# A change to a kernel

A Trainium2 kernel in raw Bass. Each change is traced through the code before it is run; then its result is given, and at the end why.

## The inputs

From the reference program:

~~~python
kernel_name = 'mk_metaformer_d1_conv_nchw128_r4_4e395d'
_drawn_inputs = setup_inputs
def setup_inputs(seed: int=0):
    np.random.seed(seed)
    _w = jnp.asarray
    def _rec_inputs():
        import jax
        import jax.numpy as jnp
        _gk = jax.random.key(seed)
        x = -7.109e-05 + 0.9999 * jax.random.normal(jax.random.fold_in(_gk, 1), (8, 32, 64, 64), jnp.float32)
        return x
    x = _rec_inputs()
    def _L0_conv_setup():
        import jax, jax.numpy as jnp
        import numpy as np
        HEADS = 4
        WS = 8
        EPS = 1e-06
        key = jax.random.key(seed)
        k1, k2, k3 = jax.random.split(key, 3)
        B, C, H, W = (8, 32, 64, 64)
        x = jax.random.normal(k1, (B, C, H, W), dtype=jnp.float32)
        norm_w = jnp.ones((C,), dtype=jnp.float32)
        norm_b = jnp.zeros((C,), dtype=jnp.float32)
        qkv_w = jax.random.normal(k2, (3 * C, C), dtype=jnp.float32) * C ** (-0.5)
        qkv_b = jnp.zeros((3 * C,), dtype=jnp.float32)
        proj_w = jax.random.normal(k3, (C, C), dtype=jnp.float32) * C ** (-0.5)
        proj_b = jnp.zeros((C,), dtype=jnp.float32)
        return {'x': x, 'norm_w': norm_w, 'norm_b': norm_b, 'qkv_w': qkv_w, 'qkv_b': qkv_b, 'proj_w': proj_w, 'proj_b': proj_b}
    _L0_conv_all = _L0_conv_setup()
    _L0_conv_in = {k: v for k, v in _L0_conv_all.items() if k in ('norm_w', 'norm_b', 'qkv_w', 'qkv_b', 'proj_w', 'proj_b')}
    del _L0_conv_all
    def _L0_ffn_setup():
        import jax, jax.numpy as jnp
        import numpy as np
        B, N, D, C, E, K = (8, 2048, 32, 32, 8, 2)
        key = jax.random.key(seed)
        k0, k1, k2 = jax.random.split(key, 3)
        x = jax.random.normal(k0, (B, N, D), dtype=jnp.float32)
        router_w = jax.random.normal(k1, (D, E), dtype=jnp.float32) * 0.05
        router_b = jnp.zeros((E,), dtype=jnp.float32)
        expert_w = jax.random.normal(k2, (E, D, C), dtype=jnp.float32) * (1.0 / np.sqrt(D))
        expert_b = jnp.zeros((E, C), dtype=jnp.float32)
        return {'x': x, 'router_w': router_w, 'router_b': router_b, 'expert_w': expert_w, 'expert_b': expert_b}
    _L0_ffn_all = _L0_ffn_setup()
    _L0_ffn_in = {k: v for k, v in _L0_ffn_all.items() if k in ('router_w', 'router_b', 'expert_w', 'expert_b')}
    del _L0_ffn_all
    return {'x': x, 'L0_conv_norm_w': _L0_conv_in['norm_w'], 'L0_conv_norm_b': _L0_conv_in['norm_b'], 'L0_conv_qkv_w': _L0_conv_in['qkv_w'], 'L0_conv_qkv_b': _L0_conv_in['qkv_b'], 'L0_conv_proj_w': _L0_conv_in['proj_w'], 'L0_conv_proj_b': _L0_conv_in['proj_b'], 'L0_ffn_router_w': _L0_ffn_in['router_w'], 'L0_ffn_router_b': _L0_ffn_in['router_b'], 'L0_ffn_expert_w': _L0_ffn_in['expert_w'], 'L0_ffn_expert_b': _L0_ffn_in['expert_b']}
def setup_inputs(seed=0):
    import zlib
    import numpy as np
    out = dict(_drawn_inputs(seed))
    spreads = {'L0_conv_norm_w': (1.0, 0.2),
     'L0_conv_norm_b': (0.0, 0.1),
     'L0_conv_qkv_b': (0.0, 0.1),
     'L0_conv_proj_b': (0.0, 0.1),
     'L0_ffn_router_b': (0.0, 0.1),
     'L0_ffn_expert_b': (0.0, 0.1)}
    factors = {}
    for name, (base, spread) in spreads.items():
        noise = np.random.default_rng([zlib.crc32(name.encode()), seed]).standard_normal(out[name].shape)
        drawn = base * np.exp(spread * noise) if base else spread * noise
        out[name] = jnp.asarray(drawn.astype(out[name].dtype))
    for name, factor in factors.items():
        out[name] = (out[name] * factor).astype(out[name].dtype)
    return out
~~~

## The kernel

This version passes the check below. Parts that the changes do not touch are left out, as marked.

~~~python
from contextlib import ExitStack
import concourse.bass as bass
from concourse import mybir
B, C, H, W = 8, 32, 64, 64
HEADS, WS, E = 4, 8, 8
D = C // HEADS
TOK = WS * WS
NW = W // WS
P = 128
IMG = P // C
GROUPS = B // IMG
CHUNK = WS * W
BANDS = H // WS
CHUNKS = GROUPS * BANDS
QUAD = 4
QUADS = CHUNKS // QUAD
PAIRS = IMG // 2
HALVES = HEADS // 2
SPLITS = 3
SCALE = float(D) ** -0.5
# ... lines 21 to 31 stand in the diff
ALU = mybir.AluOpType
ACT = mybir.ActivationFunctionType
AX = mybir.AxisListType
def metaformer_block(nc, io):
    x_v = io["x"].rearrange("(g b) c y x -> g (b c) (y x)", b=IMG)
    out_v = io["out"].rearrange("(g b) c (n y) x -> (b c) g n (y x)", b=IMG, y=WS)
    with ExitStack() as ctx:
        def sb(name, shape, dt=F32):
            return ctx.enter_context(nc.sbuf_tensor(name, shape, dt))
        def sem(name):
            return ctx.enter_context(nc.semaphore(name))
        stage = sb("stage", [P, CHUNKS * CHUNK])
# ... lines 44 to 56 stand in the diff
        squares = sb("squares", [P, QUAD, CHUNK])
        probs = sb("probs", [P, 4, CHUNK])
        scaled = [(shifted if k < IMG else probs)[:, k % IMG, :] for k in range(2 * IMG)]
        std = sb("std", [P, PIECE])
        rstd = sb("rstd", [P, PIECE])
        rstd_first = sb("rstd_first", [P, QUADS, PIECE])
        stats = sb("stats", [P, CHUNKS, 6])
# ... lines 64 to 70 left out
        neg_max = sb("neg_max", [P, 4, 2 * PAIRS * HEADS])
        gate_copy = [q_sb, k_sb]
        o_tok = sb("o_tok", [P, 2, 16, 32])
        o_rden = sb("o_rden", [P, 2, 32])
        o_norm = sb("o_norm", [P, 2, 8, 32])
# ... lines 76 to 81 left out
        weights = sb("weights_sb", [P, io["weights"].shape[1]])
        const, at = {}, 0
        for n, dims in WEIGHTS:
            cols = dims[0] * (dims[1] if len(dims) > 1 else 1)
            const[n] = weights[:, at:at + cols]
            if len(dims) > 1:
                const[n] = const[n].rearrange("p (a n) -> p a n", a=dims[0])
            at += cols
            if n == "c_eps":
                first_cols = at
        gate_in = out_sb[:, :, :].rearrange("p u n -> p (u n)")
        gate_sel = sb("gate_sel_sb", [P, 2 * IMG * P], BF16)
        qb_scaled = sb("qb_scaled", [P, 1])
        proj_bias = sb("proj_bias", [P, 1])
# ... lines 96 to 103 stand in the diff
        fold = sb("fold", [P, P])
        last_rows = sb("last_rows", [P, 1])
        psum = ctx.enter_context(nc.psum_tensor("psum", [P, 8, 512], F32))
        bank = [psum[:, i, :] for i in range(8)]
        SHARED, OUT_BANK, TURN_BANKS = 0, 1, (6, 7)
        score_banks = psum[:, 2:6, :]
        x_loaded = [sem(f"x_loaded{q}") for q in range(QUADS)]
        x_start_loaded = sem("x_start_loaded")
        first_loaded = sem("first_loaded")
        weights_loaded = sem("weights_loaded")
        gate_in_loaded = sem("gate_in_loaded")
        filled = sem("filled")
        x_win_ready = sem("x_win_ready")
# ... lines 117 to 119 left out
        ln1, ln2 = norm_sems("ln1"), norm_sems("ln2")
# ... lines 121 to 129 left out
        const_step = sem("const_step")
# ... lines 131 to 140 left out
        score_ps = sem("score_ps")
        max_done = sem("max_done")
# ... lines 143 to 147 left out
        o_recip = sem("o_recip")
        o_normed = sem("o_normed")
        o_back = sem("o_back")
        proj_ps = sem("proj_ps")
        x2_done = sem("x2_done")
        logits_ps = sem("logits_ps")
        gate_step = sem("gate_step")
# ... lines 155 to 161 stand in the diff
        pool_scaled = sem("pool_scaled")
        y_step = sem("y_step")
        summed = sem("summed")
        stored = sem("stored")
# ... lines 166 to 180 stand in the diff
                sp.dma_start(stage[:, q * QUAD * CHUNK + skip:(q + 1) * QUAD * CHUNK],
                             x_v[q // per, :, (q % per) * QUAD * CHUNK + skip:(q % per + 1) * QUAD * CHUNK]
                             ).then_inc(x_loaded[q], 16)
            def move_gates(ats):
                for j, at in enumerate(ats):
# ... lines 186 to 214 stand in the diff
            pool.sem_inc(pool_scaled, PS)
            for t in (mean_flat[:, :], ident_pad[:, :], bias_sel[:, :, :, :].rearrange("p e i c -> p (e i c)")):
                pool.memset(t, 0.0).then_inc(zeroed, 1)
            pool.memset(v_flat, 0.0).then_inc(filled, 1)
            pool.wait_ge(filled, 1)
            for b in range(2):
                pool.memset(v_cols[b * 64:b * 64 + 64, :, :, b, 1, :].rearrange("p u g d -> p (u g) d"),
                            1.0).then_inc(filled, 1)
                pool.wait_ge(filled, 2 + b)
            pool.wait_ge(x_start_loaded, 16)
            for q in range(QUADS):
                pool.wait_ge(x_loaded[q], 16)
                with pool.Fori(q * QUAD, (q + 1) * QUAD) as c:
                    pool.tensor_copy(
                        x_win[:, bass.ds(c * CHUNK, CHUNK)].rearrange("p (win y x) -> p win y x", win=NW, y=WS),
# ... lines 230 to 245 stand in the diff
                                   ALU.mult).then_inc(pool_scaled, 1)
            def store(quad, half, j):
                c = quad * (2 * QUAD) + (half * QUAD + j)
                pool.wait_ge(summed, c + (1 + SUM))
                pool.dma_start(out_v[:, bass.ds(quad, 1), half * QUAD + j, :].rearrange("p a n -> p (a n)"),
                               out_sb[:, j % 2, :]).then_inc(stored, 16)
# ... lines 252 to 263 stand in the diff
                        scale(i * 2 + u, j, 0)
                        if j >= 1:
                            store(i, u, j - 1)
                        scale(i * 2 + u, j, 1)
                        if j >= 1:
# ... lines 269 to 276 stand in the diff
            return slice(0, CHUNK) if half is None else slice(half * CHUNK // 2, (half + 1) * CHUNK // 2)
        def centre(pe, sems, quad, j, source, half=None, banks=(0, 1)):
            c = quad * QUAD + j
            if half != 1:
                pe.wait_ge(sems["squared"], c + (1 + XC - len(banks)))
            one = nc.tensor.matmul(bank[banks[j % len(banks)]][:, cols(half)], const["c_centre"][:, :], source(c, half),
                                   start=True, stop=True)
            if half != 0:
                one.then_inc(sems["centred_ps"], 1)
        def variances(pe, sems, quad, at=2, pieces=range(PIECES)):
            if pieces[0] == 0:
                pe.wait_ge(sems["std_ready"], quad + ONE)
                pe.wait_ge(sems["squared"], quad * QUAD + (QUAD + XC))
            for r in pieces:
                for j in range(QUAD):
                    last = nc.tensor.matmul(bank[at][32 * j:32 * j + 32, 0:PIECE], mean_pieces[r],
                                            squares[:, j, r * PIECE:r * PIECE + PIECE],
                                            start=(r == 0), stop=(r == PIECES - 1), skip_group_check=True)
            if pieces[-1] == PIECES - 1:
                last.then_inc(sems["var_ps"], 1)
        def spread(pe, sems, quad, js, banks, source, pieces=range(PIECES)):
            if pieces[0] == 0:
                pe.wait_ge(sems["rstd_ready"], quad + (1 + ONE))
                pe.wait_ge(sems["normed"], quad * QUAD + (js[-1] + 1 + NORMED - len(banks)))
# ... lines 301 to 307 left out
        def square(act, sems, quad, j, target, banks=(0, 1)):
            c = quad * QUAD + j
            centred = bank[banks[j % len(banks)]]
            act.wait_ge(sems["centred_ps"], c + 1)
            nc.scalar.activation(target[:, bass.ds(c * CHUNK, CHUNK)], centred[:, :], ACT.Copy)
            if j == 0:
                act.wait_ge(sems["var_ps"], quad + ONE)
            nc.scalar.activation(squares[:, j, :], centred[:, :], ACT.Square).then_inc(sems["squared"], 1)
        def deviations(act, sems, quad, eps, at=2):
            act.wait_ge(sems["var_ps"], quad + (1 + ONE))
            act.wait_ge(sems["rstd_ready"], quad + ONE)
            nc.scalar.activation(std[:, :], bank[at][:, 0:PIECE], ACT.Sqrt, bias=eps).then_inc(sems["std_ready"], 1)
        def reciprocals(dve, sems, quad):
            dve.wait_ge(sems["std_ready"], quad + (1 + ONE))
            dve.wait_ge(sems["rstd_ps"], quad * QUAD + ONE)
            nc.vector.reciprocal(rstd[:, :], std[:, :]).then_inc(sems["rstd_ready"], 1)
        def normalise(dve, sems, quad, j, target, banks):
            c = quad * QUAD + j
            at = bass.ds(c * CHUNK, CHUNK)
            dve.wait_ge(sems["rstd_ps"], c + (1 + ONE))
            nc.vector.tensor_tensor(target[:, at], target[:, at], bank[banks[j % len(banks)]][:, :],
                                    ALU.mult).then_inc(sems["normed"], 1)
# ... lines 330 to 333 left out
        def _(pe):
            for s, k in ((proj_ps, ONE), (ln1["var_ps"], ONE), (ln2["var_ps"], ONE),
                         (ln1["rstd_ps"], ONE), (ln2["rstd_ps"], ONE)):
                pe.sem_inc(s, k)
            pe.sem_inc(y_step, Y)
            pe.sem_inc(turned_ps, TURNED)
# ... lines 340 to 342 left out
            def constants(pe):
                pe.wait_ge(const_step, 2)
                for r in range(PIECES):
                    last = nc.tensor.matmul(bank[3 + r // 4][:, r % 4 * P:r % 4 * P + P],
                                            ident_pad[:, PIECES - r:PIECES - r + P], spread_one[:, :],
                                            start=True, stop=True)
                last.then_inc(spread_ps, 1)
            def fold_experts(pe):
                pe.wait_ge(const_step, 7)
                nc.tensor.matmul(bank[7][:, 2 * C:4 * C], fold[:, :], const["c_we"].rearrange("p a n -> p (a n)"),
                                 start=True, stop=False, skip_group_check=True)
                for eh in range(2):
                    nc.tensor.matmul(bank[7][:, (2 + eh) * C:(3 + eh) * C],
                                     bias_sel[:, eh, :, :].rearrange("p i c -> p (i c)"), const["c_eb"][:, 0, 0:C],
                                     start=False, stop=(eh == 1), skip_group_check=True)
            def spread_first(quad, pieces=range(PIECES)):
                spread(pe, ln1, quad, range(QUAD), LN1_BANKS, rstd_first[:, quad, :], pieces)
            for q in range(2):
# ... lines 361 to 374 stand in the diff
                for j in range(QUAD):
                    centre(pe, ln1, q, j, natural)
                    spread_first(q - 2, range(2 * j, 2 * j + 2))
                variances(pe, ln1, q)
            fold_experts(pe)
            nc.tensor.matmul(bank[7][:, 0:1], const["c_wp"][:, :], const["c_vb"][:, :],
# ... lines 381 to 390 left out
            def values(m):
                pe.wait_ge(k_done, m + 1)
                for w in range(NW):
                    for hl in range(2):
                        last = nc.tensor.matmul(bank[SHARED][64 * hl:64 * hl + 64, w * 64:w * 64 + 64],
                                                x_cur[:, w * TOK:w * TOK + TOK], const["c_wv"][:, hl, :],
                                                start=True, stop=True)
                last.then_inc(v_ps, 1)
            def scores(m, u, hf):
# ... lines 400 to 403 left out
                for pp in range(2):
                    for par in range(2):
                        win = hf * 4 + pp * 2 + par
                        for b in range(IMG):
                            rows = slice(C * b, C * b + C)
                            last = nc.tensor.matmul(score_banks[64 * par:64 * par + 64, b, pp * 256:pp * 256 + 256],
                                                    q_two[rows, u, win * TOK:win * TOK + TOK],
                                                    k_head[rows, u, :, win * TOK:win * TOK + TOK], start=True, stop=True)
                last.then_inc(score_ps, 1)
            def turn(n, v):
# ... lines 414 to 444 stand in the diff
                nc.tensor.matmul(bank[at][:, :], const["c_wp"][:, :], o_chan[:, :],
                                 start=True, stop=True).then_inc(proj_ps, 1)
            def tokens(c, half):
                at = cols(half)
                return act_all[:, bass.ds(c * CHUNK + at.start, at.stop - at.start)]
            def chunk(m, u, first=False, final=False):
                before = (m - 1, 1 - u)
                for hf in range(2):
# ... lines 453 to 465 left out
                    elif hf == 0:
                        pe.wait_ge(x2_done, CHUNKS - 2 + X2)
                        pe.wait_ge(v_done, CHUNKS * 2)
# ... lines 469 to 484 left out
                    if hf == 1 and not first:
                        if final:
                            pe.wait_ge(ln2["std_ready"], 1 + ONE)
# ... lines 488 to 514 left out
            def router(quad, half=None):
                if half != 1:
                    pe.wait_ge(ln2["normed"], quad * QUAD + (QUAD + NORMED))
                    pe.wait_ge(ln2["std_ready"], quad + (1 + ONE))
# ... lines 519 to 521 left out
                    one = nc.tensor.matmul(bank[2][32 * j:32 * j + 32, at], const["c_router"][:, 0, 0:C],
                                           t_norm[:, start + at.start:start + at.stop], start=True, stop=True)
                if half != 0:
                    one.then_inc(logits_ps, 1)
# ... lines 526 to 539 left out
            def experts(quad, j, eh):
# ... lines 541 to 544 left out
                for b in range(IMG):
                    last = nc.tensor.matmul(bank[6 + j % 2][32 * b:32 * b + 32, :], experts_sb[:, eh, :],
                                            scaled[eh * IMG + b], start=(eh == 0), stop=(eh == 1),
                                            skip_group_check=True)
                last.then_inc(y_step, 1)
            def next_norm(quad, at):
                if at < 2 * QUAD:
                    centre(pe, ln2, quad, at // 2, tokens, half=at % 2)
                if at in (8, 9):
                    if at == 8:
                        pe.wait_ge(gate_step, (quad - 1) * GATE_OPS + (1 + ONE))
# ... lines 556 to 576 left out
            pe.wait_ge(x2_done, CHUNKS - 1 + X2)
            for j in range(QUAD):
                centre(pe, ln2, 1, j, tokens)
            pe.wait_ge(gate_step, 1 + ONE)
# ... lines 581 to 584 left out
            pe.wait_ge(x2_done, CHUNKS + X2)
            for q in range(QUADS - 2):
                mixture(q, norm_next=True)
            mixture(QUADS - 2, enter=True)
            mixture(QUADS - 1)
        @block.scalar
        def _(act):
            for sems in (ln1, ln2):
# ... lines 593 to 598 stand in the diff
            act.wait_ge(first_loaded, 16)
            nc.scalar.activation(std[:, 0:3], const["c_eps"][:, :], ACT.Sqrt)
            def first_norm(quad):
                for j in range(QUAD):
                    square(act, ln1, quad, j, act_all)
                deviations(act, ln1, quad, const["c_eps"][:, 0:1])
            first_norm(0)
            first_norm(1)
            with act.Fori(0, QUADS - 2) as q:
# ... lines 608 to 620 left out
            def copy_keys(m):
                act.wait_ge(k_ps, m + 1)
                act.wait_ge(k_masks, m)
                nc.scalar.activation(k_sb[:, :], bank[0][:, :], ACT.Identity,
                                     bias=const["c_kb"][:, 0:1]).then_inc(k_done, 1)
            def mask_keys(m, u, h):
                if h == 0:
                    act.wait_ge(k_done, m + 1)
                one = nc.scalar.activation(k_head[:, u, h, :], k_sb[:, :], ACT.Copy,
                                           scale=const["c_masks"][:, IMG + h:IMG + h + 1])
                if h == HEADS - 1:
                    one.then_inc(k_masks, 1)
# ... lines 633 to 638 left out
            def exps(n, w):
                act.wait_ge(turned_ps, n * NW + (w + 1 + TURNED))
                nc.scalar.activation(probs[:, w % 4, :], bank[TURN_BANKS[w % 2]][:, :], ACT.Exp).then_inc(exp_done, 1)
            def chunk(m, u, first=False, final=False):
                for hf in range(2):
# ... lines 644 to 660 left out
                    if hf == 0:
                        if final:
                            square(act, ln2, 0, 1, t_norm, banks=(SHARED,))
                        else:
                            copy_keys(m + 1)
# ... lines 666 to 678 stand in the diff
            act.wait_ge(x_win_ready, CHUNKS)
            copy_queries(0, 0)
            copy_keys(0)
            for h in range(HEADS):
                mask_keys(0, 0, h)
            act.wait_ge(filled, 3)
            copy_values(0, 0)
            instance_deviation(1)
            chunk(0, 0, first=True)
# ... lines 688 to 697 left out
            def gate_exps(quad):
                act.wait_ge(gate_step, quad * GATE_OPS + (10 + ONE))
                nc.scalar.activation(small[:, 5, :], small[:, 4, :], ACT.Exp).then_inc(gate_exp, 1)
            def gate_logits(quad):
                act.wait_ge(logits_ps, quad + 1)
                nc.scalar.activation(logit, bank[2][:, :], ACT.Identity, bias=const["c_rb"][:, 0:1]
                                     ).then_inc(gate_step, 1)
            def gate_copies(quad, step, first=False):
                act.wait_ge(gate_step, quad * GATE_OPS + (step + ONE))
# ... lines 707 to 712 left out
                    one = nc.scalar.activation(gate_parts[:, 1, :], g_a, ACT.Copy)
                one.then_inc(gate_step, 1)
            def copy_gates(quad, j, i):
                c = quad * QUAD + j
# ... lines 717 to 728 stand in the diff
                        if norm_next and (j, i) == (1, 0):
                            deviations(act, ln2, quad + 2, const["c_eps"][:, 1:2])
                        if gate_next and (j, i) == (1, 0):
# ... lines 732 to 734 left out
                                gate_copies(quad + 1, step)
            gate_logits(0)
            layer_norm(1)
# ... lines 738 to 744 stand in the diff
        @block.vector
        def _(dve):
            for s, k in ((ln1["normed"], NORMED), (ln2["normed"], NORMED), (x2_done, X2),
                         (scaled_done, SC), (summed, SUM), (gate_step, ONE),
                         (ln1["rstd_ready"], ONE), (ln2["rstd_ready"], ONE)):
                dve.sem_inc(s, k)
            def statistics(c):
                dve.wait_ge(ln1["normed"], c + (1 + NORMED))
                nc.vector.bn_stats(stats[:, bass.ds(c, 1), :].rearrange("p a s -> p (a s)"),
                                   act_all[:, bass.ds(c * CHUNK, CHUNK)]).then_inc(stats_done, 1)
# ... lines 755 to 758 left out
            def instance_affine(g):
# ... lines 760 to 762 left out
                nc.vector.tensor_scalar(inst[:, 2, g:g + 1], inst[:, 1, g:g + 1], const["c_nw"][:, 0:1], None,
                                        ALU.mult).then_inc(inst_step, 1)
                dve.wait_ge(inst_step, g * 4 + 3)
                nc.vector.tensor_tensor(inst[:, 3, g:g + 1], moments[:, g, 0:1], inst[:, 2, g:g + 1],
                                        ALU.mult).then_inc(inst_step, 1)
# ... lines 768 to 770 left out
                nc.vector.tensor_scalar(inst_t[:, at], inst[:, 3, g:g + 1].to_broadcast([P, BANDS]),
                                        -1.0, const["c_nb"][:, 0:1], ALU.mult, ALU.add).then_inc(affine_ready, 1)
            def first_norm(quad):
                for j in range(QUAD):
                    normalise(dve, ln1, quad, j, act_all, LN1_BANKS)
            def reciprocals_first(quad):
                dve.wait_ge(ln1["std_ready"], quad + (1 + ONE))
                nc.vector.reciprocal(rstd_first[:, bass.ds(quad, 1), :].rearrange("p a n -> p (a n)"), std[:, :]
                                     ).then_inc(ln1["rstd_ready"], 1)
            def constants():
                dve.wait_ge(zeroed, 3)
                dve.wait_ge(first_loaded, 16)
# ... lines 783 to 791 stand in the diff
                nc.vector.tensor_tensor(block_ones[:, :], const["c_ident"][:, :], const["c_centre"][:, :],
                                        ALU.subtract).then_inc(const_step, 1)
                nc.vector.tensor_reduce(last_rows[:, :], const["c_ident"][:, C - 1:P:C], AX.X, ALU.add
                                        ).then_inc(const_step, 1)
                dve.wait_ge(const_step, 5)
                nc.vector.tensor_scalar(last_rows[:, :], last_rows[:, :], -float(C), None, ALU.mult
                                        ).then_inc(const_step, 1)
                dve.wait_ge(const_step, 6)
                nc.vector.scalar_tensor_tensor(out=fold[:, :], in0=block_ones[:, :], scalar=last_rows[:, 0:1],
                                               in1=const["c_ident"][:, :], op0=ALU.mult, op1=ALU.add
                                               ).then_inc(const_step, 1)
                dve.wait_ge(spread_ps, 1)
                nc.vector.tensor_copy(spread_pieces[:, :, :].rearrange("p (a r) n -> p a (r n)", a=2),
                                      psum[:, 3:5, :]).then_inc(spread_ready, 1)
# ... lines 806 to 812 left out
            dve.wait_ge(weights_loaded, 16)
# ... lines 814 to 820 left out
            for j in range(QUAD):
                normalise(dve, ln1, QUADS - 1, j, act_all, LN1_BANKS)
                if j >= 1:
                    statistics((QUADS - 1) * QUAD + j - 1)
            dve.wait_ge(bias_ps, 1)
            nc.vector.tensor_tensor(proj_bias[:, :], bank[7][:, 0:1], const["c_pb"][:, :],
                                    ALU.add).then_inc(biases_ready, 1)
            nc.vector.tensor_copy(experts_sb[:, :, :].rearrange("p a n -> p (a n)"), bank[7][:, 2 * C:4 * C]
                                  ).then_inc(experts_ready, 1)
            statistics(CHUNKS - 1)
# ... lines 831 to 845 stand in the diff
                t = o_tok[:, hf, :, :]
                nc.vector.transpose(t.rearrange("p g c -> p (g c)"), bank[OUT_BANK][:, :]).then_inc(o_turned, 1)
# ... lines 848 to 861 stand in the diff
                nc.vector.transpose(o_chan[:, hf * 256:hf * 256 + 256],
                                    o_norm[:, hf, :, :].rearrange("p g c -> p (g c)")).then_inc(o_back, 1)
            def residual(n, bank_at=0):
                dve.wait_ge(proj_ps, n + 1 + ONE)
                at = bass.ds(n * CHUNK, CHUNK)
                nc.vector.scalar_tensor_tensor(out=act_all[:, at], in0=bank[bank_at][:, :], scalar=proj_bias[:, 0:1],
                                               in1=x_win[:, at], op0=ALU.add, op1=ALU.add).then_inc(x2_done, 1)
# ... lines 869 to 883 stand in the diff
                    reciprocals(dve, ln2, 0)
            chunk(0, first=True)
            with dve.Fori(0, CHUNKS // 2 - 1) as i:
                chunk(i * 2 + 1)
                chunk(i * 2 + 2)
            chunk(CHUNKS - 1, final=True)
# ... lines 890 to 895 stand in the diff
            def g(t):
                return t.rearrange("p (g e) -> p g e", e=E)
            v = nc.vector
            rank8 = const["c_rank"][:, :].unsqueeze(1).to_broadcast([P, CHUNK // E, E])
            best, second, best_rank, second_rank, gap, e_gap, total, p_best, p_second = range(9)
            def gates(quad, n):
                dve.wait_ge(gate_step, quad * GATE_OPS + (n + ONE))
# ... lines 903 to 949 left out
            def combine(quad, j):
                c = quad * QUAD + j
                dve.wait_ge(y_step, c * 2 + (2 + Y))
                dve.wait_ge(out_free, c + 1)
                nc.vector.tensor_tensor(
                    out_sb[:, j % 2, :].rearrange("p (y win x) -> p win y x", win=NW, y=WS),
                    bank[6 + j % 2][:, :].rearrange("p (win y x) -> p win y x", win=NW, y=WS),
                    act_all[:, bass.ds(c * CHUNK, CHUNK)].rearrange("p (win y x) -> p win y x", win=NW, y=WS),
                    ALU.add).then_inc(summed, 1)
            def mixture(quad, gate_next=False, norm_next=False):
# ... lines 960 to 968 stand in the diff
                            dve.wait_ge(y_step, c * 2 + (k // IMG + 1))
                        if k % IMG != 0:
                            dve.wait_ge(gate_ps, c * 8 + (k + 1))
                            nc.vector.tensor_tensor(scaled[k], x_rep[:, j // 2, k % IMG, j % 2, :],
                                                    gate_bank(k, not norm_next), ALU.mult).then_inc(scaled_done, 1)
                        if gate_next and n < GATE_OPS and n not in ACT_STEPS:
                            gates(quad + 1, n)
                        if norm_next and n == 10:
                            reciprocals(dve, ln2, quad + 2)
# ... lines 978 to 995 left out
def _layout(i):
# ... lines 997 to 1031 left out
    c = {
# ... lines 1033 to 1035 left out
        "c_eps": np.tile(np.array([EPS_CONV, EPS_FFN, EPS_INST], f), (P, 1)),
# ... lines 1037 to 1042 left out
        "c_router": router.reshape(P, QUAD, P), "c_rb": np.tile(w["ffn_router_b"], P // E).reshape(P, 1),
        "c_rank": np.tile(np.arange(E, 0, -1, dtype=f), (P, 1)),
# ... lines 1045 to 1062 left out
~~~

## The check

Each version is built for the chip and then run in the instruction-level simulator with its race detector on. The run must end, and the outputs must be finite and agree with the reference within bounds. A version can fail by a data race, a semaphore race, a deadlock, NaN or inf, wrong values, a read of memory that it has not written, or a refusal by the build. The simulator fills memory that was never written with NaN and refuses most reads of bytes that still belong to an earlier tile.

## Change 1, to the kernel above

~~~diff
--- before.py
+++ after.py
@@ -21,11 +21,10 @@
 EPS_CONV, EPS_FFN, EPS_INST = 1e-6, 1e-5, 1e-6
 PIECES = 8
 PIECE = CHUNK // PIECES
-WEIGHTS = (("c_centre", (P,)), ("c_mean", (C,)), ("c_spread", (QUAD, P)), ("c_eps", (3,)),
+WEIGHTS = (("c_centre", (P,)), ("c_mean", (C,)), ("c_eps", (3,)), ("c_ident", (P,)), ("c_spread", (QUAD, P)),
            ("c_wq", (P,)), ("c_wk", (P,)), ("c_wv", (2, IMG * C // 2)), ("c_qb", (1,)), ("c_kb", (1,)), ("c_vb", (1,)),
            ("c_wp", (P,)), ("c_pb", (1,)), ("c_nw", (1,)), ("c_nb", (1,)), ("c_masks", (IMG + HEADS,)),
-           ("c_ident", (P,)), ("c_router", (QUAD, P)), ("c_rb", (1,)), ("c_rank", (E,)),
-           ("c_we", (2, C)), ("c_eb", (QUAD, P)))
+           ("c_router", (QUAD, P)), ("c_rb", (1,)), ("c_rank", (E,)), ("c_we", (2, C)), ("c_eb", (QUAD, P)))
 FAR = -3.0e38
 F32 = mybir.dt.float32
 BF16 = mybir.dt.bfloat16
@@ -44,13 +43,13 @@
         x_win = sb("x_win", [P, CHUNKS * CHUNK])
         act_all = sb("act_all", [P, CHUNKS * CHUNK])
         half = 2 * IMG * CHUNK
-        q_two = sb("q_two", [P, 2, CHUNK])
+        q_two = stage[:, 0:2 * CHUNK].rearrange("p (u n) -> p u n", u=2)
         k_head = stage[:, half:2 * half].rearrange("p (u h n) -> p u h n", u=2, h=HEADS)
         x_rep = stage[:, :].rearrange("p (v b j n) -> p v b j n", v=2, b=IMG, j=2)
         t_norm = x_win
         window_work = sb("window_work", [P, 4 * CHUNK])
         shifted = window_work[:, :].rearrange("p (s n) -> p s n", s=4)
-        shifted_unit = window_work[:, :].rearrange("p (u s g k) -> p u (s g) k", u=2, s=2, k=TOK)
+        shifted_unit = window_work[:, :].rearrange("p (u b h k) -> p u b h k", u=2, b=IMG, k=TOK)
         out_sb = sb("out_sb", [P, 2, CHUNK])
         v_cols = sb("v_cols", [P, 2, NW * IMG * HALVES, 2, 2, D])
         v_flat = v_cols[:].rearrange("p u g b n d -> p (u g b n d)")
@@ -96,8 +95,9 @@
         experts_sb = sb("experts_sb", [P, 2, C])
         mean_flat = sb("mean_flat", [P, PIECES * (C + 1)])
         mean_pieces = [mean_flat[:, r * C:r * C + C] for r in range(PIECES)]
-        ident_pad = sb("ident_pad", [P, PIECES + P])
-        spread_one = sb("spread_one", [P, P])
+        ident_pad = sb("ident_pad", [P, PIECES + P], BF16)
+        spread_one = sb("spread_one", [P, P], BF16)
+        ones = sb("ones", [IMG, CHUNK])
         spread_pieces = sb("spread_pieces", [P, PIECES, P])
         bias_sel = sb("bias_sel", [P, 2, IMG, C])
         block_ones = sb("block_ones", [P, P])
@@ -155,7 +155,8 @@
         gate_exp = sem("gate_exp")
         gates_in = [sem(f"gates_in{j}") for j in range(QUAD)]
         x_rep_in = [sem(f"x_rep_in{u}") for u in range(2)]
-        x_rep_pool = sem("x_rep_pool")
+        x_rep_act = [sem(f"x_rep_act{u}") for u in range(2)]
+        last_set = sem("last_set")
         gate_ps = sem("gate_ps")
         scaled_done = sem("scaled_done")
         gate_copied = sem("gate_copied")
@@ -166,15 +167,14 @@
         out_free = sem("out_free")
         XC, NORMED, X2, TURNED, EXP, SC, Y, PS, SUM, OUT, ONE = 2, 4, 3, 2, 2, 2, 2, 2, 2, 2, 1
         GATE_OPS = 25
-        POOL_IMAGES = 1
-        REPEATS = (IMG * IMG * 16, (IMG - POOL_IMAGES) * IMG * 16)
+        REPEATS, ACT_REPEATS = IMG * IMG * 16, IMG // 2 * IMG * 16
         DVE_UNITS = 2 * IMG - 2
         ACT_STEPS = (0, 21, 23)
         block = ctx.enter_context(nc.Block())
         @block.sync
         def _(sp):
             per = BANDS // QUAD
-            start = 2 * CHUNK
+            start = CHUNK
             sp.dma_start(stage[:, 0:start], x_v[0, :, 0:start]).then_inc(x_start_loaded, 16)
             for q in range(QUADS):
                 skip = start if q == 0 else 0
@@ -186,29 +186,40 @@
                     for s in range(SPLITS):
                         sp.dma_start(gate_rows[32 * s:32 * s + 32, bass.ds(at, CHUNK)],
                                      gate_parts[32 * j:32 * j + 32, s, :]).then_inc(gates_in[j], 16)
-            def repeat_tokens(at, pair):
-                for b in range(IMG if pair == 0 else IMG - POOL_IMAGES):
+            def repeat_tokens(at, pair, images=range(IMG // 2)):
+                for b in images:
                     for e in range(IMG):
-                        sp.dma_start(x_rep[32 * e:32 * e + 31, pair, b, :, :].rearrange("p j n -> p (j n)"),
-                                     t_norm[32 * b:32 * b + 31, bass.ds(at, 2 * CHUNK)]).then_inc(x_rep_in[pair], 16)
+                        sp.dma_start(x_rep[32 * e:32 * e + 32, pair, b, :, :].rearrange("p j n -> p (j n)"),
+                                     t_norm[32 * b:32 * b + 32, bass.ds(at, 2 * CHUNK)]).then_inc(x_rep_in[pair], 16)
+            def last_channels(quad):
+                sp.wait_ge(logits_ps, quad + 1)
+                at = quad * (QUAD * CHUNK)
+                sp.dma_start(t_norm[C - 1:P:C, bass.ds(at, QUAD * CHUNK)].rearrange("p (j n) -> p j n", j=QUAD),
+                             ones[:, :].unsqueeze(1).to_broadcast([IMG, QUAD, CHUNK])).then_inc(last_set, 16)
             first = [j * CHUNK for j in range(QUAD)]
-            sp.wait_ge(ln2["normed"], QUAD + NORMED)
             sp.wait_ge(filled, 5)
-            repeat_tokens(first[0], 0)
-            sp.wait_ge(filled, 6)
-            repeat_tokens(first[2], 1)
+            last_channels(0)
+            sp.wait_ge(last_set, 16)
+            repeat_tokens(first[0], 0, range(IMG))
+            repeat_tokens(first[2], 1, range(IMG))
+            last_channels(1)
             sp.wait_ge(gate_step, GATE_OPS + ONE)
             move_gates(first)
-            with sp.Fori(0, QUADS - 1) as q:
+            def quad_ahead(q, after=True):
                 used0, used1 = sp.snap(q * (2 * QUAD) + (4 + Y)), sp.snap(q * (2 * QUAD) + (8 + Y))
                 split = sp.snap(q * GATE_OPS + (2 * GATE_OPS + ONE))
                 ats = [sp.snap(q * (QUAD * CHUNK) + (QUAD + j) * CHUNK) for j in range(QUAD)]
                 sp.wait_ge(y_step, used0)
+                sp.wait_ge(last_set, sp.snap(q * 16 + 32))
                 repeat_tokens(ats[0], 0)
                 sp.wait_ge(gate_step, split)
                 move_gates(ats)
                 sp.wait_ge(y_step, used1)
                 repeat_tokens(ats[2], 1)
+                if after:
+                    last_channels(q + 2)
+            for q in range(QUADS - 1):
+                quad_ahead(q, after=(q + 2 < QUADS))
         @block.gpsimd
         def _(pool):
             pool.sem_inc(out_free, OUT)
@@ -230,16 +241,24 @@
                         stage[:, bass.ds(c * CHUNK, CHUNK)].rearrange("p (y win x) -> p win y x", win=NW, y=WS),
                     ).then_inc(x_win_ready, 1)
             pool.memset(gate_rows[:, :], 0.0).then_inc(filled, 1)
-            pool.wait_ge(x_win_ready, CHUNKS)
-            pool.wait_ge(ln1["centred_ps"], CHUNKS)
-            pool.memset(stage[:, 0:half], 1.0).then_inc(filled, 1)
-            pool.wait_ge(score_ps, 2 * CHUNKS)
-            pool.memset(stage[:, half:2 * half], 1.0).then_inc(filled, 1)
-            pool.wait_ge(filled, 6)
+            pool.memset(ones[:, :], 1.0).then_inc(filled, 1)
+            def divide(n, hf):
+                pool.wait_ge(o_recip, n * 2 + (hf + 1))
+                t = o_tok[:, hf, :, :]
+                for p in range(PAIRS):
+                    last = pool.tensor_tensor(
+                        o_norm[:, hf, :, p * 16:p * 16 + 16].rearrange("p g (b d) -> p g b d", b=2),
+                        t[:, p * 8:p * 8 + 8, :].rearrange("p g (b n d) -> p g b n d", b=2, n=2)[:, :, :, 0, :],
+                        o_rden[:, hf, p * 16:p * 16 + 16].rearrange("p (g b) -> p g b", b=2).unsqueeze(3)
+                        .to_broadcast([P, 8, 2, D]), ALU.mult)
+                last.then_inc(o_normed, 1)
+            with pool.Fori(0, CHUNKS) as n:
+                for hf in range(2):
+                    divide(n, hf)
             def scale(quad, j, i):
                 c = quad * QUAD + j
                 if j % 2 == 0 and i == 0:
-                    pool.wait_ge(x_rep_in[j // 2], quad * REPEATS[j // 2] + REPEATS[j // 2])
+                    pool.wait_ge(x_rep_in[j // 2], quad * (REPEATS - ACT_REPEATS) + REPEATS)
                 pool.wait_ge(gate_copied, c * 2 + (i + 1))
                 pool.wait_ge(y_step, c * 2 + (i + 1))
                 pool.tensor_tensor(scaled[i * IMG], x_rep[:, j // 2, 0, j % 2, :], gate_copy[i][:, :],
@@ -252,12 +271,6 @@
             def left(quad, half, j):
                 pool.wait_ge(stored, quad * (2 * QUAD * 16) + (half * QUAD + j + 1) * 16)
                 pool.sem_inc(out_free, 1)
-            def repeat_tokens(quad, b):
-                at = (quad * QUAD + 2) * CHUNK
-                pool.wait_ge(y_step, quad * (2 * QUAD) + Y)
-                for e in range(IMG):
-                    pool.dma_start(x_rep[32 * e:32 * e + 31, 1, b, :, :].rearrange("p j n -> p (j n)"),
-                                   t_norm[32 * b:32 * b + 31, bass.ds(at, 2 * CHUNK)]).then_inc(x_rep_pool, 16)
             with pool.Fori(0, QUADS // 2) as i:
                 for u in range(2):
                     for j in range(QUAD):
@@ -269,8 +282,6 @@
                             left(i, u, j - 1)
                         if j == 0 and u == 1:
                             left(i, 0, QUAD - 1)
-                        if j < POOL_IMAGES:
-                            repeat_tokens(i * 2 + u, IMG - 1 - j)
                     store(i, u, QUAD - 1)
                 left(i, 1, QUAD - 1)
         def cols(half):
@@ -361,14 +372,13 @@
                 for j in range(QUAD):
                     if q == 0 and j == 0:
                         pe.wait_ge(x_start_loaded, 16)
-                    if j == (2 if q == 0 else 0):
+                    if j == (1 if q == 0 else 0):
                         pe.wait_ge(x_loaded[q], 16)
                     centre(pe, ln1, q, j, natural)
                 if q == 0:
+                    constants(pe)
                     pe.wait_ge(mean_ready, 1)
                 variances(pe, ln1, q)
-                if q == 0:
-                    constants(pe)
             pe.wait_ge(spread_ready, 1)
             for q in range(2, QUADS):
                 pe.wait_ge(x_loaded[q], 16)
@@ -414,31 +424,28 @@
                 if v % 2 == 0:
                     pe.wait_ge(shifted_done, n * 4 + (v // 2 + 1))
                 pe.wait_ge(exp_done, n * NW + (v + 1))
-                unit, pp = v // 2, v % 2
-                for half_b in range(2):
-                    for hh in range(HALVES):
-                        k = half_b * HALVES + hh
-                        at = pp * 256 + hh * P
-                        last = nc.tensor.transpose(bank[TURN_BANKS[v % 2]][:, k * P:k * P + P],
-                                                   shifted[:, unit % 2 * 2 + half_b, at:at + P], const["c_ident"][:, :])
+                unit, hh = v // 2, v % 2
+                for b in range(IMG):
+                    heads = shifted_unit[:, unit % 2, b, HALVES * hh:HALVES * hh + HALVES, :]
+                    last = nc.tensor.transpose(bank[TURN_BANKS[v % 2]][:, b * P:b * P + P],
+                                               heads.rearrange("p h k -> p (h k)"), const["c_ident"][:, :])
                 last.then_inc(turned_ps, 1)
             def weigh(n, u, v):
-                hf, ip, pp = v // 4, v // 2 % 2, v % 2
+                hf, pp, hh = v // 4, v // 2 % 2, v % 2
                 if v == 0:
                     pe.wait_ge(v_done, n * 2 + 2)
                 if v % 4 == 0:
                     pe.wait_ge(o_turned, n * 2 + hf)
                 pe.wait_ge(exp_done, n * NW + (v + 1 + EXP))
                 for par in range(2):
-                    for hh in range(HALVES):
-                        for half_b in range(2):
-                            b, win = ip * 2 + half_b, hf * 4 + pp * 2 + par
-                            at, k = hh * 256 + (win % 4) * TOK, half_b * HALVES + hh
-                            last = nc.tensor.matmul(
-                                bank[OUT_BANK][C * b:C * b + C, at:at + TOK],
-                                v_cols[:, u, (win * IMG + b) * HALVES + hh, :, :, :].rearrange("p b n d -> p (b n d)"),
-                                probs[:, v % 4, k * P + par * TOK:k * P + par * TOK + TOK],
-                                start=True, stop=True)
+                    win = pp * 2 + par
+                    at = hh * 256 + win * TOK
+                    for b in range(IMG):
+                        group = ((hf * 4 + win) * IMG + b) * HALVES + hh
+                        last = nc.tensor.matmul(bank[OUT_BANK][C * b:C * b + C, at:at + TOK],
+                                                v_cols[:, u, group, :, :, :].rearrange("p b n d -> p (b n d)"),
+                                                probs[:, v % 4, b * P + par * TOK:b * P + par * TOK + TOK],
+                                                start=True, stop=True)
                 last.then_inc(pv_ps, 1)
             def project(n, at=SHARED):
                 pe.wait_ge(o_back, n * 2 + 2)
@@ -593,6 +600,8 @@
                 act.sem_inc(sems["squared"], XC)
                 act.sem_inc(sems["std_ready"], ONE)
             act.sem_inc(exp_done, EXP)
+            for u in range(2):
+                act.sem_inc(x_rep_act[u], ONE)
             act.dma_start(weights[:, 0:first_cols], io["weights"][:, 0:first_cols]).then_inc(first_loaded, 16)
             act.dma_start(weights[:, first_cols:], io["weights"][:, first_cols:]).then_inc(weights_loaded, 16)
             act.dma_start(gate_in, io["gate_sel"]).then_inc(gate_in_loaded, 16)
@@ -666,13 +675,16 @@
                     exps(m, 4 * hf)
                     if hf == 0 and final:
                         square(act, ln2, 0, 2, t_norm, banks=(SHARED,))
+                    elif hf == 0:
+                        mask_keys(m + 1, 1 - u, 0)
                     elif not final:
-                        mask_keys(m + 1, 1 - u, 2 * hf)
+                        mask_keys(m + 1, 1 - u, 3)
                     exps(m, 4 * hf + 1)
                     if hf == 0 and final:
                         square(act, ln2, 0, 3, t_norm, banks=(SHARED,))
-                    elif not final:
-                        mask_keys(m + 1, 1 - u, 2 * hf + 1)
+                    elif hf == 0:
+                        mask_keys(m + 1, 1 - u, 1)
+                        mask_keys(m + 1, 1 - u, 2)
             instance_deviation(0)
             act.wait_ge(affine_ready, 1)
             current(0)
@@ -717,12 +729,23 @@
                 act.wait_ge(gate_ps, c * 8 + (i * IMG + 1))
                 act.wait_ge(pool_scaled, c * 2 + (i + 1))
                 nc.scalar.activation(gate_copy[i][:, :], bank[4][:, :], ACT.Copy).then_inc(gate_copied, 1)
+            def repeat_tokens(quad, pair, b):
+                act.wait_ge(y_step, (quad - 1) * 2 * QUAD + (4 * pair + 4 + Y))
+                act.wait_ge(last_set, quad * 16 + 16)
+                at = (quad * QUAD + 2 * pair) * CHUNK
+                for e in range(IMG):
+                    act.dma_start(x_rep[32 * e:32 * e + 32, pair, b, :, :].rearrange("p j n -> p (j n)"),
+                                  t_norm[32 * b:32 * b + 32, at:at + 2 * CHUNK]).then_inc(x_rep_act[pair], 16)
             def mixture(quad, gate_next=False, norm_next=False):
                 if gate_next:
                     gate_logits(quad + 1)
                 for j in range(QUAD):
                     for i in range(2):
                         copy_gates(quad, j, i)
+                        if j == 0 and quad > 0:
+                            repeat_tokens(quad, 1, 2 + i)
+                        if j == 2 and quad + 1 < QUADS:
+                            repeat_tokens(quad + 1, 0, 2 + i)
                         if norm_next and j == 0:
                             square(act, ln2, quad + 2, 2 * i, t_norm)
                             square(act, ln2, quad + 2, 2 * i + 1, t_norm)
@@ -738,7 +761,7 @@
             gate_exps(0)
             for step in (21, 23):
                 gate_copies(0, step, first=True)
-            with act.Fori(0, QUADS - 2) as q:
+            for q in range(QUADS - 2):
                 mixture(q, gate_next=True, norm_next=True)
             mixture(QUADS - 2, gate_next=True)
             mixture(QUADS - 1)
@@ -783,9 +806,9 @@
                 nc.vector.tensor_copy(mean_flat[:, :].rearrange("p (r q) -> p r q", r=PIECES)[:, :, 0:C:PIECES],
                                       const["c_mean"][:, 0:C:PIECES].unsqueeze(1).to_broadcast([P, PIECES, IMG])
                                       ).then_inc(mean_ready, 1)
+                dve.wait_ge(weights_loaded, 16)
                 nc.vector.tensor_reduce(spread_one[:, :], const["c_spread"].rearrange("p j n -> p n j"),
-                                        AX.X, ALU.add).then_inc(const_step, 1)
-                dve.wait_ge(weights_loaded, 16)
+                                        AX.X, ALU.max).then_inc(const_step, 1)
                 nc.vector.tensor_copy(ident_pad[:, PIECES:PIECES + P], const["c_ident"][:, :]).then_inc(const_step, 1)
                 nc.vector.tensor_copy(bias_sel[:, :, :, C - 1],
                                       const["c_ident"][:, 0:E].rearrange("p (e i) -> p e i", e=2)).then_inc(const_step, 1)
@@ -831,15 +854,16 @@
             instance_moments(1)
             dve.wait_ge(gate_in_loaded, 16)
             nc.vector.tensor_copy(gate_sel[:, :], gate_in)
-            def shift(m, hf, ip):
-                unit = hf * 2 + ip
+            def shift(m, hf, pp):
+                unit = hf * 2 + pp
                 dve.wait_ge(score_ps, m * 2 + (hf + 1))
-                t = score_banks[:, 2 * ip:2 * ip + 2, :].rearrange("p b (g k) -> p (b g) k", k=TOK)
-                nc.vector.tensor_reduce(neg_max[:, unit, :], t, AX.X, ALU.max, negate=True).then_inc(max_done, 1)
+                t = score_banks[:, :, pp * 256:pp * 256 + 256].rearrange("p b (h k) -> p b h k", k=TOK)
+                m_t = neg_max[:, unit, :].rearrange("p (b h) -> p b h", h=HEADS)
+                nc.vector.tensor_reduce(m_t, t, AX.X, ALU.max, negate=True).then_inc(max_done, 1)
                 dve.wait_ge(max_done, m * 4 + (unit + 1))
                 dve.wait_ge(turned_ps, m * NW + (2 * unit - 2 + TURNED))
-                nc.vector.tensor_tensor(shifted_unit[:, unit % 2, :, :], t,
-                                        neg_max[:, unit, :].unsqueeze(2).to_broadcast([P, 2 * PAIRS * HEADS, TOK]),
+                nc.vector.tensor_tensor(shifted_unit[:, unit % 2, :, :, :], t,
+                                        m_t.unsqueeze(3).to_broadcast([P, IMG, HEADS, TOK]),
                                         ALU.add).then_inc(shifted_done, 1)
             def divide(n, hf):
                 dve.wait_ge(pv_ps, n * NW + (4 * hf + 4))
@@ -848,14 +872,6 @@
                 dve.wait_ge(o_turned, n * 2 + (hf + 1))
                 nc.vector.reciprocal(o_rden[:, hf, :], t.rearrange("p g (b n d) -> p (g b) n d", b=2, n=2)[:, :, 1, 0]
                                      ).then_inc(o_recip, 1)
-                dve.wait_ge(o_recip, n * 2 + (hf + 1))
-                for p in range(PAIRS):
-                    last = nc.vector.tensor_tensor(
-                        o_norm[:, hf, :, p * 16:p * 16 + 16].rearrange("p g (b d) -> p g b d", b=2),
-                        t[:, p * 8:p * 8 + 8, :].rearrange("p g (b n d) -> p g b n d", b=2, n=2)[:, :, :, 0, :],
-                        o_rden[:, hf, p * 16:p * 16 + 16].rearrange("p (g b) -> p g b", b=2).unsqueeze(3)
-                        .to_broadcast([P, 8, 2, D]), ALU.mult)
-                last.then_inc(o_normed, 1)
             def turn_back(n, hf):
                 dve.wait_ge(o_normed, n * 2 + (hf + 1))
                 dve.wait_ge(proj_ps, n + ONE)
@@ -869,15 +885,15 @@
             def chunk(m, first=False, final=False):
                 for hf in range(2):
                     shift(m, hf, 0)
+                    if not first:
+                        turn_back(m - 1, hf)
                     shift(m, hf, 1)
                     if hf == 0 and first:
                         instance_affine(1)
                     if hf == 0 and not first:
                         divide(m - 1, 1)
-                        turn_back(m - 1, 1)
                     if hf == 1:
                         divide(m, 0)
-                        turn_back(m, 0)
                     if hf == 1 and not first:
                         residual(m - 1)
                 if final:
@@ -890,6 +906,7 @@
             for j in range(QUAD):
                 normalise(dve, ln2, 0, j, t_norm, LN2_FIRST)
             divide(CHUNKS - 1, 1)
+            turn_back(CHUNKS - 1, 0)
             turn_back(CHUNKS - 1, 1)
             def wide(k):
                 return small[:, k, :].unsqueeze(2).to_broadcast([P, CHUNK // E, E])
@@ -960,9 +977,8 @@
                 for j in range(QUAD):
                     c = quad * QUAD + j
                     if j % 2 == 0:
-                        dve.wait_ge(x_rep_in[j // 2], quad * REPEATS[j // 2] + REPEATS[j // 2])
-                    if j == 2:
-                        dve.wait_ge(x_rep_pool, quad * (POOL_IMAGES * IMG * 16) + POOL_IMAGES * IMG * 16)
+                        dve.wait_ge(x_rep_in[j // 2], quad * (REPEATS - ACT_REPEATS) + REPEATS)
+                        dve.wait_ge(x_rep_act[j // 2], quad * ACT_REPEATS + ONE)
                     for k in range(2 * IMG):
                         n = j * 2 * IMG + k
                         if k % IMG == 1:
~~~

### Trace

1. Inventory of the hunks, in order.
 - `WEIGHTS`: `c_ident` and `c_spread` now stand right after `c_eps`, so `c_spread` leaves the first weights DMA.
 - `q_two` becomes `stage[:, 0:1024]`; `shifted_unit` becomes (u, b, h, k).
 - `ident_pad` and `spread_one` are BF16; `ones` [4, 512] is new.
 - `x_rep_act[2]` and `last_set` replace `x_rep_pool`; `REPEATS` = 256, `ACT_REPEATS` = 128.
 - SP: `start` = 512, 32-row repeats, `last_channels`, unrolled `quad_ahead`.
 - Pool: the memsets of `stage` and the Pool repeats go; `ones` and a `divide` loop come.
 - PE: `constants` moves before `variances`; `turn` and `weigh` are re-indexed.
 - ACT: initial increments, `mask_keys` order, `repeat_tokens`, a Python loop.
 - DVE: the reduce uses max and waits earlier; `shift` goes by `pp`; the multiply leaves `divide`; `turn_back` moves; new waits.

2. Weights. `first_cols` now ends after `c_centre`, `c_mean` and `c_eps`. DVE reads `c_mean` after `first_loaded`, then `dve.wait_ge(weights_loaded, 16)` precedes both the `c_spread` and `c_ident` reads. PE's `constants` waits `const_step` 2. DVE reaches 2 without any PE product, needing only `zeroed` 3 and the two DMAs, so the earlier position cannot form a cycle. Banks 3 and 4 are disjoint from centring banks 0, 1 and variance bank 2.

3. Does BF16 lose values? The identity is exact. `spread_one` equals the old sum if each (p, n) has at most one nonzero, nonnegative entry over j, and is exact if that entry is 1. The builder line for `c_spread` is left out. Both matmul operands are BF16 and the output is fp32 PSUM; max does no accumulation in low precision.

4. First load: `start` = 512 covers chunk 0. PE waits `x_loaded[0]` at j = 1, and Pool waits both semaphores. Every read is covered.

5. `q_two` in `stage`. Who still reads `stage` when ACT first writes it? Pool's copies are closed by `act.wait_ge(x_win_ready, CHUNKS)`, which stands before `copy_queries(0, 0)`. PE's centring reads are closed by ACT's own `act.wait_ge(sems["centred_ps"], c + 1)` up to c = 15. `k_head` starts at 4096, so there is no overlap with 0:1024. At the far end SP overwrites through `x_rep` only after `logits_ps` 1. That matmul stands behind all scores on PE, and the Trainium skill (TensorE: Matmul & The Clock Gate) says matmuls complete in program order.

6. Attention indices. PE writes score column `pp*256 + h*64 + k` in bank b. `shift` with pp = 0 takes [P, 4, 4, 64]; `m_t` is [P, 4, 4] of 16 columns; `shifted_unit` holds 2*4*4*64 = 2048 columns, the size of `window_work`.
 - `turn` v = 5: unit 2, hh 1, heads 2 and 3 of each image, slot 0, output column b*128. `weigh` v = 5: hf 1, pp 0, hh 1, windows 4 and 5, columns 256 and 320, probabilities at b*128 + par*64. Rows are (head, key) as before.
 - Slot reuse: unit 2 waits `turned_ps` m*8+2+2, which is turns 0 and 1 done.
 - Do score writes now overtake a shift? The `scores` loop touches all four banks already in its first pp, and no wait stands inside it. Its opening waits are left out and unchanged; they had to cover both shifts before as well.

7. Pool `divide`. `o_tok[hf]` and `o_rden[hf]` are written by DVE and published by `o_recip`; for (3, 1) the wait is 8, matching the eighth reciprocal. Two multiplies run, the second increments. Each Q7 core keeps its own partitions in order, and completion needs all eight, so `o_normed` covers both. All operands are SBUF, legal for this engine.
 - Could Pool overwrite `o_norm[0]` while DVE transposes it? `turn_back(m-1, 0)` precedes `divide(m, 0)` on DVE, and Pool waits for the latter's reciprocal.
 - Could DVE overwrite `o_tok[1]`? Before `divide(m, 1)` it passes `turn_back(m-1, 1)`, which waits `o_normed` 2m.

8. Moved `turn_back`. The order of `o_back` increments stays (n,0), (n,1). `turn_back(m-1, 0)` needs `proj_ps` m-1+1, project(m-2), already required by `residual(m-2)` one chunk earlier. `turn_back(m-1, 1)` now follows `shift(m, 1, 0)`, needing scores of half 1 and turns 0, 1. A cycle would require PE to put project(m-1) ahead of those. That part of PE's chunk is left out; the printed branch `if hf == 1 and not first:` suggests late work, with score issue one half ahead, but is not proof. The tail issues `divide(15,1)`, then both halves back: `o_back` reaches 32.

9. Masks on ACT. Half 0 does heads 0, 1, 2; half 1 does 3. All four run, head 3 still increments `k_masks` last. Head 2 uses the same slot that head 0 was already free to write.

10. `filled`: v 1, columns 2 and 3, `gate_rows` 4, `ones` 5. SP waits 5. No printed wait asks for 6 any longer.

11. `last_channels`. Rows 31, 63, 95, 127 of `t_norm` become 1 only after `logits_ps` quad+1, when the router has read them. A copied row 31 then equals the old constant row of `x_rep`.
 - `last_set`: 16 is awaited before the second DMA, 32 before the third, 48 before the fourth. One DMA is in flight at a time, so no partial counts mix.
 - Does SP stall at `logits_ps` 2 before `move_gates(first)`? PE centres quad 1 ahead of its mixtures, and ACT waits `logits_ps` 2 in `gate_logits(1)` before any gate copy. Router(1) itself is in left-out lines, but the placement fits.
 - q = 0 later waits `logits_ps` 3, which ACT also needs on entering mixture(1).

12. Repeats. SP totals per pair: 256, 384, 512, 640, as quad*128 + 256. ACT totals with the initial 1: 129, 257, 385, as quad*128 + 1. Pool reads only image 0, an SP image; DVE waits both semaphores.
 - Overwriting: pair 0 of quad 1 waits `y_step` 4+Y, pair 1 waits 8+Y, after all products of the old tokens.
 - ACT stall: in mixture(1), j = 0, it waits for quad 0's last product, whose gate copies it has already made. At mixture(0), j = 2, it waits products of j = 0, 1, likewise supplied. For quad 3, `last_set` 64 follows `y_step` 18 and `logits_ps` 4, both due by mixture(1)'s end.
 - The initial 1 on a DMA semaphore goes against the Trainium skill's rule (DMA: Bandwidth & Descriptors) that it be 0 at first DMA use. Counting stays exact: the one is added long before the first DMA on the same engine, and 129 needs all 128 DMA counts. Whether a builder check objects is not shown.
 - `sp.snap` now receives Python integers; its acceptance is not shown either.

13. Weighing. No printed line gives a race, cycle or bad value. The remaining doubts are the order of project and scores in the left-out PE chunk, the offset of 1 on `x_rep_act`, and `snap` on integers. The riskiest new access is Pool writing `o_norm` beside DVE's transposes, closed by `pool.wait_ge(o_recip, n * 2 + (hf + 1))` together with the earlier `turn_back`. The forecast is a pass.

Verdict before the run: it passes the check (chance of passing: 77 in 100).

### Result

The version passed the check. It also gave the right result on a Trainium2 chip.

## Why change 1 passed

A near version read memory that it had not written, or went out of bounds:

~~~text
RuntimeError: Attempt to read data for sbuf tensor weights_sb (id: 33) accessed memory that's uninitialized
~~~

From that version to this one:

~~~diff
--- before.py
+++ after.py
@@ -807,7 +807,7 @@
                                       const["c_mean"][:, 0:C:PIECES].unsqueeze(1).to_broadcast([P, PIECES, IMG])
                                       ).then_inc(mean_ready, 1)
+                dve.wait_ge(weights_loaded, 16)
                 nc.vector.tensor_reduce(spread_one[:, :], const["c_spread"].rearrange("p j n -> p n j"),
                                         AX.X, ALU.max).then_inc(const_step, 1)
-                dve.wait_ge(weights_loaded, 16)
                 nc.vector.tensor_copy(ident_pad[:, PIECES:PIECES + P], const["c_ident"][:, :]).then_inc(const_step, 1)
                 nc.vector.tensor_copy(bias_sel[:, :, :, C - 1],
~~~

The regrouped `WEIGHTS` puts `c_ident` and `c_spread` behind `c_eps`. Since `first_cols` is taken at `c_eps`, both now arrive with the second DMA, `weights[:, first_cols:]`, which signals `weights_loaded`; `first_loaded` covers only `c_centre`, `c_mean` and `c_eps`. In DVE's `constants`, the reduce over `const["c_spread"]` is the first read of those columns. The line `dve.wait_ge(weights_loaded, 16)` now stands before it, and before the `c_ident` copy that follows.

The near version kept that wait one instruction lower, after the reduce. Of the two weight loads, only the first was then awaited before the reduce (by `first_loaded`; the other wait there, `zeroed`, is for Pool's memsets), and its run stopped with `weights_sb` read while "uninitialized". The message names the tensor, not the instruction; the moved wait is the only differing line, so the `c_spread` reduce is the reader. Before the change the lower place was sound, because `c_spread` stood before `c_eps` and came with the first DMA.

The rule comes from the code and the message: a slice of one SBUF tensor filled by two DMAs is readable only once the DMA that carries it is known complete, and the semaphore of the earlier DMA does not show that for the later one. The Trainium skill (DMA: Bandwidth & Descriptors) adds that only the full 16 means the data has landed. The version also gave the right result on the chip.

The trace in hindsight. The forecast was right. Step 2 decided it: it placed `c_spread` in the second load and named the wait before both reads. Step 13 ranked Pool's `o_norm` write as riskiest instead; that is a ranking, not a false count. Step 3 rested on the unseen values of `c_spread`, step 6 on the unseen opening waits of `scores`, step 8 on PE's unseen order of project and scores, and step 11 on the unseen place of the router. The pass settles that the build accepts `sp.snap` on integers and the starting 1 on `x_rep_act`, that no cycle forms in the runs made, and that the values are right.

To carry over. When a reordered weight table moves an entry across the boundary between two load DMAs, check each first read of that entry against a wait on the semaphore of the DMA that now carries it.
